# A change to a kernel

A Trainium2 kernel in raw Bass. Each change is traced through the code before it is run; then its result is given, and at the end why.

## The inputs

From the reference program:

~~~python
kernel_name = 'mk_seq_preln_d1_jaxref_r2_d8caa2'
_drawn_inputs = setup_inputs
def setup_inputs(seed: int=0):
    np.random.seed(seed)
    _w = jnp.asarray
    def _L0_attn_setup():
        import jax, jax.numpy as jnp
        import numpy as np
        EMBED_DIM = 512
        NUM_HEADS = 16
        HEAD_DIM = EMBED_DIM // NUM_HEADS
        FEATURE_EPS = 1e-06
        DEN_EPS = 1e-06
        key = jax.random.key(seed)
        k_x, k_qw, k_qb, k_ow, k_ob = jax.random.split(key, 5)
        b, l = (2, 1024)
        x = jax.random.normal(k_x, (b, l, EMBED_DIM), dtype=jnp.float32)
        s = 1.0 / np.sqrt(EMBED_DIM)
        qkv_w = jax.random.uniform(k_qw, (3 * EMBED_DIM, EMBED_DIM), minval=-s, maxval=s, dtype=jnp.float32)
        qkv_b = jax.random.uniform(k_qb, (3 * EMBED_DIM,), minval=-s, maxval=s, dtype=jnp.float32)
        out_w = jax.random.uniform(k_ow, (EMBED_DIM, EMBED_DIM), minval=-s, maxval=s, dtype=jnp.float32)
        out_b = jax.random.uniform(k_ob, (EMBED_DIM,), minval=-s, maxval=s, dtype=jnp.float32)
        return {'x': x, 'qkv_w': qkv_w, 'qkv_b': qkv_b, 'out_w': out_w, 'out_b': out_b}
    _L0_attn_in = _L0_attn_setup()
    def _L0_ffn_setup():
        import jax, jax.numpy as jnp
        import numpy as np
        EPS = 1e-05
        key = jax.random.key(seed)
        kx, kw, kb = jax.random.split(key, 3)
        B, S, K, N = (8, 4096, 512, 512)
        x = jax.random.normal(kx, (B, S, K), dtype=jnp.float32)
        W = jax.random.normal(kw, (N, K), dtype=jnp.float32) * 0.02
        weight_scale = jnp.maximum(jnp.max(jnp.abs(W), axis=1, keepdims=True) / 127.0, EPS)
        weight_int8 = jnp.clip(jnp.round(W / weight_scale), -128, 127).astype(jnp.int8)
        bias = jax.random.normal(kb, (N,), dtype=jnp.float32) * 0.01
        return {'x': x, 'weight_int8': weight_int8, 'weight_scale': weight_scale, 'bias': bias}
    _L0_ffn_in = _L0_ffn_setup()
    _d = {'L0_attn_x': _L0_attn_in['x'], 'L0_attn_qkv_w': _L0_attn_in['qkv_w'], 'L0_attn_qkv_b': _L0_attn_in['qkv_b'], 'L0_attn_out_w': _L0_attn_in['out_w'], 'L0_attn_out_b': _L0_attn_in['out_b'], 'L0_ffn_weight_int8': _L0_ffn_in['weight_int8'], 'L0_ffn_weight_scale': _L0_ffn_in['weight_scale'], 'L0_ffn_bias': _L0_ffn_in['bias']}
    _x0 = _d['L0_attn_x']
    _d['L0_attn_x'] = jax.random.normal(jax.random.fold_in(jax.random.key(seed), 1), (8, 1024, 512), dtype=_x0.dtype)
    del _x0
    return _d
def setup_inputs(seed=0):
    import zlib
    import numpy as np
    out = dict(_drawn_inputs(seed))
    spreads = {}
    factors = {'L0_attn_qkv_b': 3.677, 'L0_ffn_bias': 6.282}
    for name, (base, spread) in spreads.items():
        noise = np.random.default_rng([zlib.crc32(name.encode()), seed]).standard_normal(out[name].shape)
        drawn = base * np.exp(spread * noise) if base else spread * noise
        out[name] = jnp.asarray(drawn.astype(out[name].dtype))
    for name, factor in factors.items():
        out[name] = (out[name] * factor).astype(out[name].dtype)
    return out
~~~

## The kernel

This version passes the check below. Parts that the changes do not touch are left out, as marked.

~~~python
from contextlib import ExitStack
import numpy as np
import concourse.bass as bass
from concourse import mybir
ALU = mybir.AluOpType
ACT = mybir.ActivationFunctionType
AX = mybir.AxisListType
F32 = mybir.dt.float32
F32R = mybir.dt.float32r
BF16 = mybir.dt.bfloat16
F16 = mybir.dt.float16
I8 = mybir.dt.int8
I32 = mybir.dt.int32
P = 128
LN_EPS = 1e-05
FEATURE_EPS = 1e-06
# ... lines 17 to 22 left out
def build(nc, x, qkv_wt, qkv_b, qk_b, out_wt, out_b, ffn_wt, ffn_scale, ffn_bias, out):
    B, L, E = x.shape
    HEADS = 16
    D = E // HEADS
    EC = E // P
    CHUNK = P
    CB = L // CHUNK
    GROUP = 2
    GT = GROUP * CHUNK
    N = B * CB
    HG = HEADS // 4
    QK = 2 * HG
    VW = D + 1
    HB = HEADS // 2
# ... lines 37 to 43 stand in the diff
    SCORE_FACTOR = SCORE_TOP / (D * QK_TOP ** 2)
    x_t = x.rearrange("b (c p) e -> (b c) p e", p=P)
    out_t = out.rearrange("b (c p) e -> (b c) p e", p=P)
    x1_spill = nc.dram_tensor("x1_spill", (N, P, E), F32, kind="Internal").ap()
    def tile_of(dram, n):
        return dram[n] if isinstance(n, int) else dram[bass.ds(n, 1)].rearrange("a p e -> (a p) e")
    with ExitStack() as top:
        def sem(name):
            return top.enter_context(nc.semaphore(name))
        def buf(stack, name, shape, dt=F32):
            return stack.enter_context(nc.sbuf_tensor(name, shape, dt))
        ident = buf(top, "ident", [P, P])
        ident_bf = buf(top, "ident_bf", [P, P], BF16)
        all_stats = buf(top, "all_stats", [P, B, CB, 4])
        ffn_w = buf(top, "ffn_w", [P, EC, E], BF16)
# ... lines 59 to 65 stand in the diff
        x_loaded = [sem(f"x_loaded{i}") for i in range(CB)]
        x1_stored = [sem(f"x1_stored{i}") for i in range(CB)]
        qk_hi_done = sem("qk_hi_done")
        qk_lo_done = sem("qk_lo_done")
        stacked = [sem("keys_stacked"), sem("queries_stacked")]
        ln_stats = sem("ln_stats")
# ... lines 72 to 74 left out
        ln_step = sem("ln_step")
        xn_ready = sem("xn_ready")
        xb_ready = sem("xb_ready")
        xt_ready = sem("xt_ready")
        xt_hi_done = sem("xt_hi_done")
# ... lines 80 to 85 stand in the diff
        sc_copied = sem("sc_copied")
        sc_low = sem("sc_low")
        masked = sem("masked")
        v_hi_done = sem("v_hi_done")
        v_lo_done = sem("v_lo_done")
# ... lines 91 to 94 left out
        power_step = sem("power_step")
        kn_ready = sem("kn_ready")
        kn_copied = sem("kn_copied")
# ... lines 98 to 112 left out
        def upto(b, c, per=1, k=None):
            return (b * CB + c) * per + (per if k is None else k)
        def upto_inner(b, c, per=1, k=None):
            return (b * (CB - 1) + c) * per + (per if k is None else k)
# ... lines 117 to 119 left out
                body(b, False, False)
            body(B - 1, False, True)
        with ExitStack() as one:
            w_hi = buf(one, "w_hi", [P, EC, 3 * E], F32R)
            w_lo = buf(one, "w_lo", [P, EC, 3 * E], F32R)
# ... lines 125 to 131 stand in the diff
            xn = buf(one, "xn", [P, GROUP, E])
            stats = buf(one, "stats", [P, GROUP, 6])
            mv = buf(one, "mv", [P, GROUP, 2])
            ve = buf(one, "ve", [P, GROUP])
            sq = buf(one, "sq", [P, GROUP])
# ... lines 137 to 141 left out
            xt_hi = buf(one, "xt_hi", [P, 2, EC, GT], F32R)
            xt_lo = buf(one, "xt_lo", [P, 2, EC, GT], F32R)
            q_t = buf(one, "q_t", [P, 2, HG, GT])
            k_t = buf(one, "k_t", [P, 2, HG, GT])
            v1 = buf(one, "v1", [P, 2, GROUP, HEADS, VW])
            v_hi = buf(one, "v_hi", [P, 2, GROUP, HEADS, VW], F16)
            v_lo = buf(one, "v_lo", [P, 2, GROUP, HEADS, VW], F16)
            am_hi = buf(one, "am_hi", [P, 4, HG, CHUNK], F16)
            am_lo = buf(one, "am_lo", [P, 4, HG, CHUNK], F16)
            qk_hi = buf(one, "qk_hi", [P, QK, GT], F16)
            qk_lo = buf(one, "qk_lo", [P, QK, GT], F16)
            stack = buf(one, "stack", [P, 2, 2, HEADS, GT], F16)
# ... lines 154 to 157 left out
            ffn_i8 = slab[0].bitcast(I32)[:, 0:E].rearrange("p (c n) -> p c n", c=EC)
            ones_bf = buf(one, "ones_bf", [P, P], BF16)
            sums = buf(one, "sums", [P, 4])
            bounds = buf(one, "bounds", [P, 4])
            largest = buf(one, "largest", [P, 3])
# ... lines 163 to 168 stand in the diff
            v_bias_scaled = buf(one, "v_bias_scaled", [P, E])
            kn = buf(one, "kn", [P, HG, P])
            state = buf(one, "state", [P, HG, 4, VW])
            den = buf(one, "den", [P, 2, HB])
            rden = buf(one, "rden", [P, 2, HB])
            attn = buf(one, "attn", [P, HEADS, D])
# ... lines 175 to 178 left out
            def bank(name, shape):
                return one.enter_context(nc.psum_tensor(name, shape, F32))
            unit = bank("unit", [P, 2, 512])
            sc = bank("sc", [P, 2, HG, CHUNK])
# ... lines 183 to 185 left out
            UNITS = [[("xt", 0)] + [("qk", i) for i in range(2, QK)],
                     [("xt", 1), ("v", 0), ("v", 1), ("qk", 0), ("qk", 1)]]
            order = UNITS[0] + UNITS[1]
            unit_bank = {u: n % 2 for n, u in enumerate(order)}
            assert len(order) % 2 == 0
            def projections_of(c, last):
                units = [(c // GROUP + (2 if u in UNITS[1] and u[0] == "qk" else 1), u) for u in UNITS[c % GROUP][1:]]
                return [(g, u) for g, u in units if not (last and g >= CB // GROUP)]
# ... lines 194 to 196 left out
            def _(sp):
# ... lines 198 to 217 left out
                def stack_parts(b, g, kq):
                    units = slice(kq * HG, (kq + 1) * HG)
                    sp.wait_ge(qk_lo_done, upto(b, GROUP * g, QK // GROUP, (kq + 1) * HG))
                    for s, part in enumerate(((qk_hi, qk_hi, qk_lo), (qk_hi, qk_lo, qk_hi))[kq]):
                        for r in range(4):
                            sp.dma_start(stack[s * D:(s + 1) * D, g % 2, kq, r * HG:(r + 1) * HG, :],
                                         part[r * D:(r + 1) * D, units, :]).then_inc(stacked[kq], 16)
# ... lines 225 to 227 left out
                def body(b, first, last):
                    for c in range(CB):
                        if not (last and c // GROUP + 1 >= CB // GROUP):
                            stack_parts(b, c // GROUP + 1, c % GROUP)
                        move_x(b, c, first, last)
                def move_x(b, c, first, last):
# ... lines 234 to 236 left out
                    if last and c > 0:
# ... lines 238 to 247 left out
            def _(pool):
                pool.memset(ident[:, :], 0.0).then_inc(pool_consts, 1)
                pool.memset(state[:, :, :, :], 0.0).then_inc(pool_consts, 1)
                pool.memset(v1[:, :, :, :, :], 1.0).then_inc(pool_consts, 1)
                pool.memset(ones_bf[:, :], 1.0).then_inc(pool_consts, 1)
                pool.wait_ge(pool_consts, 4)
                pool.affine_select(out=ident[:, :], in_=ident[:, :], compare_op=ALU.not_equal, fill=1.0,
                                   base=0, pattern=[[-1, P]], channel_multiplier=1).then_inc(pool_consts, 1)
                def add_bias(b, c):
# ... lines 257 to 268 stand in the diff
                            pool.wait_ge(sc_low, upto(b, c, 4, r + 1))
                            pool.nop(nofuse=True)
                            for am in (am_hi, am_lo):
                                ins = pool.affine_select(out=am[:, r, :, :], in_=am[:, r, :, :], compare_op=ALU.is_ge,
                                                         fill=0.0, base=0, pattern=[[0, HG], [1, CHUNK]],
                                                         channel_multiplier=-1)
                            ins.then_inc(masked, 1)
                            if r == 1:
# ... lines 277 to 282 stand in the diff
                last_user = [None, None]
                def take_bank(b, kind, c, i):
                    n = unit_bank[(kind, c % GROUP if kind == "xt" else i)]
                    if last_user[n]:
                        was, wc, wi = last_user[n]
                        if was == "xt":
                            pe.wait_ge(xt_lo_done, upto(b, wc))
                        elif was == "qk":
                            pe.wait_ge(qk_done, upto(b, wc, QK // GROUP, wi + 1))
                        else:
                            pe.wait_ge(v_done, upto(b, wc))
                    last_user[n] = (kind, c, i)
                    return unit[:, n, :]
# ... lines 296 to 301 left out
                def project_qk(b, g, i):
                    f = ((i + HG) % QK) * P
                    dst = take_bank(b, "qk", GROUP * g, i)
# ... lines 305 to 307 left out
                    for n, (k, wp, xp) in enumerate(terms):
                        mm = pe.matmul(dst[:, 0:GT], wp[:, k, f:f + P], xp[:, g % 2, k, :],
                                       start=(n == 0), stop=(n == len(terms) - 1))
                    mm.then_inc(qk_ready, 1)
                def project_v(b, g, j):
                    dst = take_bank(b, "v", GROUP * g + j, j)
                    terms = [(k, wp, xp) for k in range(EC) for wp, xp in ((w_hi, xt_hi), (w_lo, xt_hi), (w_hi, xt_lo))]
                    for n, (k, wp, xp) in enumerate(terms):
                        mm = pe.matmul(dst, xp[:, g % 2, k, j * P:(j + 1) * P], wp[:, k, 2 * E:3 * E],
                                       start=(n == 0), stop=(n == len(terms) - 1))
                    mm.then_inc(v_ready, 1)
                def project(b, g, u):
                    (project_qk if u[0] == "qk" else project_v)(b, g, u[1])
                def place(c):
                    return (c // GROUP) % 2, slice(c % GROUP * P, (c % GROUP + 1) * P)
                def scores(b, c, r, first):
                    par, at = place(c)
# ... lines 325 to 330 left out
                    for g in range(HG):
                        h = r * HG + g
                        mm = pe.matmul(sc[:, r % 2, g, :], stack[0:3 * D, par, 0, h, at], stack[0:3 * D, par, 1, h, at],
                                       start=True, stop=True)
                    mm.then_inc(sc_ready, 1)
                def transpose_attn(b, c):
                    pe.wait_ge(attn_ready, upto(b, c, 2))
                    if c % CB < CB - 1:
                        pe.wait_ge(kn_copied, upto_inner(b, c))
# ... lines 340 to 343 left out
                def project_out(b, c):
                    pe.wait_ge(at_lo_done, upto(b, c))
                    terms = [(k, wp, xp) for k in range(EC) for wp, xp in ((wo_hi, at_hi), (wo_lo, at_hi), (wo_hi, at_lo))]
                    for n, (k, wp, xp) in enumerate(terms):
                        mm = pe.matmul(misc[:, :], xp[:, k, :], wp[:, k, :], start=(n == 0), stop=(n == len(terms) - 1))
                    mm.then_inc(op_ready, 1)
                def transpose_keys(b, c, first):
                    par, at = place(c)
                    if not (first and c == 0):
                        pe.wait_ge(x1_ready, upto(b, c - 1))
                    for g in range(HG):
                        mm = pe.transpose(misc[:, g * P:(g + 1) * P], k_t[:, par, g, at], ident[:, :])
                    mm.then_inc(kn_ready, 1)
                def outputs(b, c, half, first):
                    par, at = place(c)
# ... lines 359 to 364 left out
                    if c > 0:
                        pe.wait_ge(s_updated, upto_inner(b, c - 1, 2, half + 1))
                        for i in range(2):
                            g = 2 * half + i
                            pe.matmul(o[:, half, i * 4 * VW:(i + 1) * 4 * VW], q_t[:, par, g, at],
# ... lines 370 to 380 left out
                def keys_values(b, c, half, first):
                    par, _at = place(c)
                    if half == 0:
                        pe.wait_ge(kn_copied, upto_inner(b, c))
                    if not (first and c == 0 and half == 0):
                        pe.wait_ge(s_updated, upto_inner(b, c, 2, half))
                    for i in range(2):
                        g = 2 * half + i
                        mm = pe.matmul(st[:, i * 4 * VW:(i + 1) * 4 * VW], kn[:, g, :],
                                       v1[:, par, c % GROUP, 4 * g:4 * g + 4, :].rearrange("p h w -> p (h w)"),
                                       start=True, stop=True)
                    mm.then_inc(st_ready, 1)
                pe.wait_ge(pool_consts, 5)
                for c in range(GROUP):
                    transpose_x(0, c)
                for i in range(EC + 1):
                    pe.wait_ge(squares_ready, i + 1)
                    rows = P if i < EC else 1
                    for n, dst in enumerate(sum_banks):
# ... lines 400 to 403 left out
                for u in [("qk", i) for i in range(QK)] + [("v", j) for j in range(GROUP)]:
                    project(0, 0, u)
                for c in range(GROUP, AHEAD):
                    transpose_x(0, c)
                for i in range(2):
                    project(0, 1, ("qk", i))
                def body(b, first, last):
                    if not first:
                        for i in range(2):
                            last_user[unit_bank[("qk", i)]] = ("qk", GROUP, i)
                    for c in range(CB):
                        todo = projections_of(c, last)
                        def projections(n):
                            for g, u in todo[:n]:
                                project(b, g, u)
                            del todo[:n]
                        if not (last and c >= CB - AHEAD):
                            transpose_x(b, c + AHEAD)
# ... lines 422 to 425 left out
                        projections(2 if c % GROUP == 0 else 1)
                        scores(b, c, 2, first)
                        scores(b, c, 3, first)
                        if c % GROUP == 1:
                            projections(1)
                        if not (first and c == 0):
                            project_out(b, c - 1)
                        projections(1)
# ... lines 434 to 436 left out
                        if c % GROUP == 0:
                            projections(1)
# ... lines 439 to 441 left out
                        projections(len(todo))
# ... lines 443 to 448 left out
            def _(act):
                consts = [(qk_bias[:, :], qk_b),
# ... lines 451 to 453 left out
                for s, (dst, src) in zip(consts_loaded, consts):
                    act.dma_start(dst, src).then_inc(s, 16)
                def ln_root(b, g):
                    act.wait_ge(ln_var, b * (CB // GROUP) + g + 1)
                    act.activation(sq[:, :], ve[:, :], ACT.Sqrt).then_inc(ln_sqrt, 1)
                def split_x(b, c):
                    act.wait_ge(xt_ready, upto(b, c))
# ... lines 461 to 471 stand in the diff
                                   ACT.Copy).then_inc(v_hi_done, 1)
                def copy_scores(b, c, r, first):
                    if r == 0 and not (first and c == 0):
                        act.wait_ge(o_ready, upto(b, c - 1, 2))
                    act.wait_ge(sc_ready, upto(b, c, 4, r + 1))
                    act.activation(am_hi[:, r, :, :], sc[:, r % 2, :, :], ACT.Copy, scale=SCORE_FACTOR).then_inc(sc_copied, 1)
                def split_attn(b, c):
                    act.wait_ge(at_ready, upto(b, c))
                    act.activation(at_hi[:, :, :], misc[:, :].rearrange("p (c n) -> p c n", c=EC),
                                   ACT.Copy).then_inc(at_hi_done, 1)
# ... lines 482 to 484 left out
                for i in range(EC):
                    act.wait_ge(w_loaded[i % 2], 16 * (i // 2 + 1))
                    if i >= 2:
                        act.wait_ge(sums_ready, i - 1)
                    act.activation(w_hi[:, i, :], stage[:, i % 2, :], ACT.Copy).then_inc(w_hi_done, 1)
                    act.activation(squares[:, i % 2, :], stage[:, i % 2, :], ACT.Square).then_inc(squares_ready, 1)
                act.wait_ge(consts_loaded[3], 16)
                act.wait_ge(sums_ready, EC - 1)
# ... lines 493 to 501 stand in the diff
                                   ACT.Copy).then_inc(w_hi_done, 1)
# ... lines 503 to 508 stand in the diff
                    for c in range(CB):
# ... lines 510 to 534 stand in the diff
                            act.dma_start(ffn_i8, ffn_wt.rearrange("(c p) n -> p c n", p=P)).then_inc(consts_loaded[6], 16)
                        if last and c == CB - 1:
                            act.wait_ge(consts_loaded[6], 16)
                            act.activation(ffn_w[:, :, :], ffn_i8.bitcast(I8), ACT.Copy).then_inc(ffn_w_ready, 1)
                batches(act, body)
                split_attn(B - 1, CB - 1)
            @block.vector
            def _(dve):
                def ln_moments(b, g, first):
                    for j in range(GROUP):
                        c = GROUP * g + j
                        dve.wait_ge(x_loaded[c % CB], (b + c // CB + 1) * 16)
                        dve.bn_stats(stats[:, j, :], xs[:, c % CB, :]).then_inc(ln_stats, 1)
                    for j in range(GROUP):
                        dve.wait_ge(ln_stats, upto(b, GROUP * g + j))
                        dve.nop(nofuse=True)
                        dve.bn_aggr(mv[:, j, :], stats[:, j, :]).then_inc(ln_mv, 1)
                    dve.wait_ge(ln_mv, upto(b, GROUP * g + 1))
                    dve.tensor_scalar(ve[:, :], mv[:, :, 1], LN_EPS, None, ALU.add).then_inc(ln_var, 1)
                def ln_normalise(b, g):
# ... lines 555 to 558 left out
                    dve.tensor_tensor(t0[:, :], r0[:, :], r0[:, :], ALU.mult).then_inc(ln_step, 1)
                    dve.wait_ge(ln_step, n * LN_STEPS + 2)
                    dve.tensor_tensor(t1[:, :], t0[:, :], ve[:, :], ALU.mult).then_inc(ln_step, 1)
                    dve.wait_ge(ln_step, n * LN_STEPS + 3)
                    dve.tensor_scalar(t2[:, :], t1[:, :], -0.5, 1.5, ALU.mult, ALU.add).then_inc(ln_step, 1)
                    dve.wait_ge(ln_step, n * LN_STEPS + 4)
                    dve.tensor_tensor(rstd[:, :], r0[:, :], t2[:, :], ALU.mult).then_inc(ln_step, 1)
                    dve.wait_ge(ln_step, n * LN_STEPS + 5)
                    for j in range(GROUP):
                        c = GROUP * g + j
                        if not (isinstance(b, int) and b * CB + c < GROUP):
                            dve.wait_ge(xt_ready, upto(b, c - GROUP))
                        dve.tensor_scalar(xn[:, j, :], xs[:, c % CB, :], mv[:, j, 0:1], rstd[:, j:j + 1],
                                          ALU.subtract, ALU.mult).then_inc(xn_ready, 1)
                def split_x(b, c):
                    par, at = (c // GROUP) % 2, slice(c % GROUP * P, (c % GROUP + 1) * P)
# ... lines 575 to 599 stand in the diff
                                             in1=am_hi[:, r, :, :], op0=ALU.mult, op1=ALU.subtract).then_inc(sc_low, 1)
                def split_attn(b, c):
                    dve.wait_ge(at_hi_done, upto(b, c))
                    dve.tensor_tensor(at_lo[:, :, :], misc[:, :].rearrange("p (c n) -> p c n", c=EC),
                                      at_hi[:, :, :].bitcast(F32), ALU.subtract).then_inc(at_lo_done, 1)
                def residual(b, c):
                    dve.wait_ge(op_ready, upto(b, c))
                    dve.wait_ge(xb_ready, upto(b, c))
                    dve.tensor_tensor(xs[:, c % CB, :], misc[:, :], xs[:, c % CB, :], ALU.add).then_inc(x1_ready, 1)
# ... lines 609 to 620 left out
                def den_max(b, c, half):
                    dve.wait_ge(o_ready, upto(b, c, 2, half + 1))
                    dve.tensor_scalar(den[:, half, :], o[:, half, 0:HB * VW].rearrange("p (h w) -> p h w", w=VW)[:, :, D],
                                      den_eps[:, 0:1], v_scale[:, 0:1], ALU.max, ALU.mult).then_inc(den_ready, 1)
# ... lines 625 to 627 left out
                def normalise(b, c, half, first):
# ... lines 629 to 631 left out
                    dve.tensor_tensor(attn[:, half * HB:(half + 1) * HB, :],
                                      o[:, half, 0:HB * VW].rearrange("p (h w) -> p h w", w=VW)[:, :, 0:D],
                                      rden[:, half, :].unsqueeze(2).to_broadcast([P, HB, D]), ALU.mult).then_inc(attn_ready, 1)
                def add_to_state(b, c, half):
                    dve.wait_ge(st_ready, upto_inner(b, c, 2, half + 1))
                    if c > 0:
                        dve.wait_ge(s_updated, upto_inner(b, c - 1, 2, half + 1))
                    for r in range(4):
                        own = state[D * r:D * (r + 1), 2 * half:2 * half + 2, r, :]
                        new = st[D * r:D * (r + 1), 0:8 * VW].rearrange("p (g h w) -> p g h w", g=2, h=4)[:, :, r, :]
                        if c == 0:
                            ins = dve.tensor_copy(own, new)
                        else:
                            ins = dve.tensor_tensor(own, new, own, ALU.add)
# ... lines 646 to 669 stand in the diff
                    ins.then_inc(power_step, 1)
                    dve.wait_ge(power_step, n[0])
                dve.wait_ge(bounds_ready, 1)
                step(dve.tensor_scalar(largest[:, 0:2], bounds[:, 0:2], FEATURE_EPS, None, ALU.add))
                step(dve.tensor_scalar(largest[:, 2:3], bounds[:, 2:3], SMALLEST, None, ALU.max))
                step(dve.tensor_scalar(powers[:, :].bitcast(I32), largest[:, :].bitcast(I32), EXPONENT_BITS, None, ALU.bitwise_and))
                step(dve.reciprocal(inverse[:, :], powers[:, :]))
# ... lines 677 to 692 stand in the diff
                                      wo_hi[:, 2 * h:2 * h + 2, :].bitcast(F32), ALU.subtract).then_inc(w_lo_done, 1)
                ln_moments(0, 2, True)
# ... lines 695 to 711 stand in the diff
                        split_scores(b, c, 0)
                        split_scores(b, c, 1)
                        if not (first and c == 0):
# ... lines 715 to 744 stand in the diff
                        normalise(b, c, 1, first)
                        if c < CB - 1:
# ... lines 747 to 753 stand in the diff
                            split_qk(b, g, (4, 5))
                batches(dve, body)
                split_attn(B - 1, CB - 1)
                residual(B - 1, CB - 1)
                x1_moments(B - 1, CB - 1)
                keep_stats(B - 1)
        with ExitStack() as two:
# ... lines 761 to 815 left out
            def _(sp):
                for t in range(LEAD):
                    sp.dma_start(x1[:, t, :], x1_spill[t]).then_inc(x1_loaded[t], 16)
                def body(i, first, last):
                    for t in range(RING):
                        if not (last and t + LEAD >= RING):
# ... lines 822 to 828 left out
            def _(pool):
                pool.wait_ge(row_max_ready, 1)
                pool.wait_ge(consts_loaded[5], 16)
                pool.partition_all_reduce(all_max[:, :], row_max[:, :], P, bass.bass_isa.ReduceOp.max).then_inc(all_max_ready, 1)
                def body(i, first, last):
                    for t in range(RING):
# ... lines 835 to 837 left out
                        pool.tensor_tensor(x1b[:, t % 4, :], x1[:, t, :], fb_row[:, :], ALU.add).then_inc(x1b_ready, 1)
                rounds(pool, body)
            @block2.tensor
            def _(pe):
# ... lines 842 to 856 left out
                def body(i, first, last):
# ... lines 858 to 864 left out
            def _(act):
                act.dma_start(fb_row[:, :], ffn_bias.partition_broadcast(P)).then_inc(consts_loaded[5], 16)
                act.dma_start(dq_row[:, :], ffn_scale.rearrange("n a -> (n a)").partition_broadcast(P)).then_inc(consts_loaded[4], 16)
# ... lines 868 to 870 left out
                def fetch(i, first):
# ... lines 872 to 874 left out
                    act.activation(cur[:, :, :], src, ACT.Copy).then_inc(cur_ready, 1)
                    act.wait_ge(cur_ready, i + 1)
                def scale_tile(i, t, first):
# ... lines 878 to 880 left out
                    act.activation(u[:, t % 4, :], x1[:, t, :], ACT.Identity, bias=cur[:, 1, t:t + 1],
                                   scale=cur[:, 0, t:t + 1]).then_inc(u_ready, 1)
                def copy_transposed(i, t, first):
# ... lines 884 to 886 left out
                    act.activation(xq_t[:, t % 2, :, :], tp[t % 2][:, 0:EC, :], ACT.Copy).then_inc(xq_t_ready, 1)
# ... lines 888 to 891 left out
                def body(i, first, last):
# ... lines 893 to 907 left out
            def _(dve):
# ... lines 909 to 913 left out
                def step(ins):
                    n[0] += 1
                    ins.then_inc(step2, 1)
                dve.wait_ge(batch_stats, B)
                step(dve.tensor_scalar(ve_all[:, :], col(1), LN_EPS, None, ALU.add))
                step(dve.tensor_tensor(above[:, :], col(2), col(0), ALU.subtract))
                step(dve.tensor_tensor(below[:, :], col(0), col(3), ALU.subtract))
                after()
                step(dve.tensor_tensor(far[:, :], above[:, :], below[:, :], ALU.max))
                dve.wait_ge(root_ready, 1)
                step(dve.reciprocal(r0_all[:, :], sq_all[:, :]))
                after()
                step(dve.tensor_tensor(t0_all[:, :], r0_all[:, :], r0_all[:, :], ALU.mult))
                after()
                step(dve.tensor_tensor(t1_all[:, :], t0_all[:, :], ve_all[:, :], ALU.mult))
                after()
                step(dve.tensor_scalar(t2_all[:, :], t1_all[:, :], -0.5, 1.5, ALU.mult, ALU.add))
                after()
                step(dve.tensor_tensor(rstd_all[:, :], r0_all[:, :], t2_all[:, :], ALU.mult))
                after()
                step(dve.tensor_tensor(absmax[:, :], far[:, :], rstd_all[:, :], ALU.mult))
# ... lines 935 to 937 left out
                step(dve.tensor_scalar(x_scale[:, :], all_max[:, :], 1.0 / INT8_MAX, SCALE_EPS, ALU.mult, ALU.max))
                after()
                step(dve.reciprocal(inv_scale[:, :], x_scale[:, :]))
                after()
                scale_of = affine[:, :, 0, :]
                dve.tensor_scalar(scale_of, rstd_all[:, :].rearrange("p (b c) -> p b c", b=B), inv_scale[:, 0:1], None,
                                  ALU.mult).then_inc(affine_ready, 1)
                dve.wait_ge(affine_ready, 1)
                dve.scalar_tensor_tensor(out=affine[:, :, 1, :], in0=all_stats[:, :, :, 0], scalar=-1.0, in1=scale_of,
                                         op0=ALU.mult, op1=ALU.mult).then_inc(affine_ready, 1)
                dve.wait_ge(consts_loaded[4], 16)
                dve.tensor_scalar(dq[:, :], dq_row[:, :], x_scale[:, 0:1], None, ALU.mult).then_inc(dq_ready, 1)
                def quantise(i, t, first):
# ... lines 951 to 953 left out
                    dve.tensor_scalar(xq[:, t % 4, :], u[:, t % 4, :], ROUND_MAGIC, ROUND_MAGIC, ALU.add, ALU.subtract
                                      ).then_inc(xq_ready, 1)
                def scale_back(i, t, first):
# ... lines 957 to 959 left out
                    dve.tensor_tensor(y[:, t % 4, :], acc[t % 4][:, :], dq[:, :], ALU.mult).then_inc(y_ready, 1)
                def add_residual(i, t, first):
# ... lines 962 to 965 left out
                    dve.tensor_tensor(res[:, t % RING, :], y[:, t % 4, :], x1b[:, t % 4, :], ALU.add).then_inc(res_ready, 1)
                dve.wait_ge(dq_ready, 1)
                BACK = 2
                def body(i, first, last):
# ... lines 970 to 980 left out
def kernel(L0_attn_x, L0_attn_qkv_w, L0_attn_qkv_b, L0_attn_out_w, L0_attn_out_b, L0_ffn_weight_int8,
# ... lines 982 to 985 left out
    E = L0_attn_x.shape[-1]
# ... lines 987 to 998 left out
    ins = [nc.dram_tensor(name, a.shape, mybir.dt.from_np(a.dtype), kind="ExternalInput").ap() for name, a in arrays.items()]
    out = nc.dram_tensor("out", arrays["x"].shape, F32, kind="ExternalOutput").ap()
# ... lines 1001 to 1003 left out
~~~

## The check

Each version is built for the chip and then run in the instruction-level simulator with its race detector on. The run must end, and the outputs must be finite and agree with the reference within bounds. A version can fail by a data race, a semaphore race, a deadlock, NaN or inf, wrong values, a read of memory that it has not written, or a refusal by the build. The simulator fills memory that was never written with NaN and refuses most reads of bytes that still belong to an earlier tile.

## Change 1, to the kernel above

~~~diff
--- before.py
+++ after.py
@@ -37,7 +37,7 @@
     AHEAD = 2 * GROUP
     STACK_DMAS = 12
     LN_STEPS = 5
-    POWER_STEPS = 9
+    POWER_STEPS = 13
     QK_TOP = 2.0 ** 14
     V_TOP = 2.0 ** 14
     SCORE_TOP = 2.0 ** 13
@@ -59,7 +59,6 @@
         w_loaded = [sem(f"w_loaded{i}") for i in range(2)]
         consts_loaded = [sem(f"const_loaded{i}") for i in range(7)]
         pool_consts = sem("pool_consts")
-        bias_ready = sem("bias_ready")
         w_hi_done = sem("w_hi_done")
         w_lo_done = sem("w_lo_done")
         ffn_w_ready = sem("ffn_w_ready")
@@ -80,6 +79,7 @@
         xt_lo_done = sem("xt_lo_done")
         qk_ready = sem("qk_ready")
         qk_done = sem("qk_done")
+        q_eps_done = sem("q_eps_done")
         v_ready = sem("v_ready")
         v_done = sem("v_done")
         sc_ready = sem("sc_ready")
@@ -125,7 +125,7 @@
             wo_hi = buf(one, "wo_hi", [P, EC, E], F32R)
             wo_lo = buf(one, "wo_lo", [P, EC, E], F32R)
             qk_bias = buf(one, "qk_bias", [P, QK])
-            qk_bias_eps = buf(one, "qk_bias_eps", [P, QK])
+            qk_bias_scaled = buf(one, "qk_bias_scaled", [P, QK])
             v_bias = buf(one, "v_bias", [P, E])
             o_bias = buf(one, "o_bias", [P, E])
             xs = buf(one, "xs", [P, CB, E])
@@ -163,6 +163,8 @@
             powers = buf(one, "powers", [P, 3])
             inverse = buf(one, "inverse", [P, 3])
             qk_scale = buf(one, "qk_scale", [P, 2])
+            eps_scaled = buf(one, "eps_scaled", [P, 2])
+            kn_eps = buf(one, "kn_eps", [P, 1])
             a_scale = buf(one, "a_scale", [P, 1])
             v_scale = buf(one, "v_scale", [P, 1])
             den_eps = buf(one, "den_eps", [P, 1])
@@ -257,12 +259,21 @@
                     pool.wait_ge(xn_ready, upto(b, c))
                     pool.tensor_tensor(xs[:, c % CB, :], xs[:, c % CB, :], o_bias[:, :], ALU.add).then_inc(xb_ready, 1)
                 pool.wait_ge(consts_loaded[2], 16)
-                for c in range(AHEAD):
+                for c in range(GROUP):
                     add_bias(0, c)
+                def add_eps(b, g):
+                    for i in range(HG):
+                        pool.wait_ge(qk_done, upto(b, GROUP * g, QK // GROUP, HG + i + 1))
+                        pool.nop(nofuse=True)
+                        pool.tensor_scalar(q_t[:, g % 2, i, :], q_t[:, g % 2, i, :], eps_scaled[:, 0:1], None, ALU.add
+                                           ).then_inc(q_eps_done, 1)
                 def split_values(b, c):
                     at = (slice(None), (c // GROUP) % 2, c % GROUP)
                     pool.wait_ge(v_hi_done, upto(b, c))
                     pool.tensor_tensor(v_lo[at], v1[at], v_hi[at], ALU.subtract).then_inc(v_lo_done, 1)
+                add_eps(0, 0)
+                for c in range(GROUP, AHEAD):
+                    add_bias(0, c)
                 def body(b, first, last):
                     for c in range(CB):
                         for r in range(4):
@@ -277,6 +288,8 @@
                                 split_values(b, c)
                         if not (last and c >= CB - AHEAD):
                             add_bias(b, c + AHEAD)
+                        if c % GROUP == 0 and not (last and c // GROUP + 1 >= CB // GROUP):
+                            add_eps(b, c // GROUP + 1)
                 batches(pool, body)
             @block.tensor
             def _(pe):
@@ -461,11 +474,21 @@
                     act.activation(xt_hi[:, (c // GROUP) % 2, :, c % GROUP * P:(c % GROUP + 1) * P],
                                    unit[:, unit_bank[("xt", c % GROUP)], :].rearrange("p (c n) -> p c n", c=EC),
                                    ACT.Copy).then_inc(xt_hi_done, 1)
+                def features(b, g, i):
+                    f = (i + HG) % QK
+                    act.wait_ge(qk_ready, upto(b, GROUP * g, QK // GROUP, i + 1))
+                    act.activation((k_t if i < HG else q_t)[:, g % 2, i % HG, :], unit[:, unit_bank[("qk", i)], 0:GT], ACT.Relu,
+                                   bias=qk_bias_scaled[:, f:f + 1],
+                                   scale=(qk_scale[:, 1:2] if i < HG else qk_scale[:, 0:1])).then_inc(qk_done, 1)
                 def split_qk(b, g, units):
                     for i in units:
-                        act.wait_ge(qk_done, upto(b, GROUP * g, QK // GROUP, i + 1))
-                        act.activation(qk_hi[:, i, :], (k_t if i < HG else q_t)[:, g % 2, i % HG, :], ACT.Copy,
-                                       scale=(qk_scale[:, 1:2] if i < HG else qk_scale[:, 0:1])).then_inc(qk_hi_done, 1)
+                        if i < HG:
+                            act.wait_ge(qk_done, upto(b, GROUP * g, QK // GROUP, i + 1))
+                            act.activation(qk_hi[:, i, :], k_t[:, g % 2, i, :], ACT.Identity, bias=eps_scaled[:, 1:2]
+                                           ).then_inc(qk_hi_done, 1)
+                        else:
+                            act.wait_ge(q_eps_done, upto(b, GROUP * g, HG // GROUP, i - HG + 1))
+                            act.activation(qk_hi[:, i, :], q_t[:, g % 2, i - HG, :], ACT.Copy).then_inc(qk_hi_done, 1)
                 def split_values(b, c):
                     act.wait_ge(v_done, upto(b, c))
                     act.activation(v_hi[:, (c // GROUP) % 2, c % GROUP, :, :], v1[:, (c // GROUP) % 2, c % GROUP, :, :],
@@ -493,9 +516,15 @@
                 act.activation(squares[0:1, EC % 2, :], bias_row, ACT.Square).then_inc(squares_ready, 1)
                 act.wait_ge(sums_read, 3)
                 act.activation(bounds[:, 0:3], sums[:, 0:3], ACT.Sqrt, scale=2.0 * E * 1.01).then_inc(bounds_ready, 1)
+                act.wait_ge(power_step, POWER_STEPS)
+                for i in range(2):
+                    features(0, 0, i)
                 ln_root(0, 1)
-                act.wait_ge(power_step, POWER_STEPS)
-                split_qk(0, 0, range(QK))
+                for i in range(2, QK):
+                    features(0, 0, i)
+                    if i < 6:
+                        split_qk(0, 0, (i - 2,))
+                split_qk(0, 0, range(4, QK))
                 for h in range(2):
                     act.wait_ge(w_loaded[h], 16 * (EC // 2 + 1))
                     act.activation(wo_hi[:, 2 * h:2 * h + 2, :], stage[:, h, 0:2 * E].rearrange("p (c n) -> p c n", c=2),
@@ -503,6 +532,8 @@
                 ln_root(0, 2)
                 for c in range(GROUP, AHEAD):
                     split_x(0, c)
+                for i in range(2):
+                    features(0, 1, i)
                 act.wait_ge(pool_consts, 5)
                 act.activation(ident_bf[:, :], ident[:, :], ACT.Copy).then_inc(ffn_w_ready, 1)
                 def body(b, first, last):
@@ -510,25 +541,36 @@
                         if not (last and c >= CB - AHEAD):
                             split_x(b, c + AHEAD)
                         more = not (last and c // GROUP + 1 >= CB // GROUP)
+                        todo = [(g, u[1]) for g, u in projections_of(c, last) if u[0] == "qk"]
+                        def next_features(n):
+                            for g, i in todo[:n]:
+                                features(b, g, i)
+                            del todo[:n]
                         copy_scores(b, c, 0, first)
                         copy_scores(b, c, 1, first)
+                        if not (first and c == 0):
+                            split_attn(b, c - 1)
                         if c % GROUP == 0:
                             for j in range(GROUP):
                                 split_values(b, c + j)
-                        if not (first and c == 0):
-                            split_attn(b, c - 1)
+                        if c % GROUP == 0:
+                            next_features(2)
                         if more:
                             split_qk(b, c // GROUP + 1, (6, 7) if c % GROUP == 1 else (0, 1))
                         copy_scores(b, c, 2, first)
                         copy_scores(b, c, 3, first)
                         if more and c % GROUP == 0:
                             split_qk(b, c // GROUP + 1, (2, 3))
+                        if c % GROUP == 0:
+                            next_features(1)
                         if c % GROUP == 1 and not (last and c // GROUP + 3 >= CB // GROUP):
                             ln_root(b, c // GROUP + 3)
                         if c < CB - 1:
                             act.wait_ge(kn_ready, upto_inner(b, c))
                             act.activation(kn[:, :, :], misc[:, :].rearrange("p (g n) -> p g n", g=HG),
-                                           ACT.Copy, scale=a_scale[:, 0:1]).then_inc(kn_copied, 1)
+                                           ACT.Identity, bias=kn_eps[:, 0:1], scale=SCORE_FACTOR).then_inc(kn_copied, 1)
+                        next_features(1)
+                        next_features(len(todo))
                         if more and c % GROUP == 0:
                             split_qk(b, c // GROUP + 1, (4, 5))
                         if last and c == CB - 2:
@@ -575,25 +617,21 @@
                     dve.wait_ge(xt_hi_done, upto(b, c))
                     dve.tensor_tensor(xt_lo[:, par, :, at], unit[:, unit_bank[("xt", c % GROUP)], :].rearrange("p (c n) -> p c n", c=EC),
                                       xt_hi[:, par, :, at].bitcast(F32), ALU.subtract).then_inc(xt_lo_done, 1)
-                def finish_projection(b, g, u):
-                    kind, i = u
-                    if kind == "qk":
-                        f = (i + HG) % QK
-                        dve.wait_ge(qk_ready, upto(b, GROUP * g, QK // GROUP, i + 1))
-                        dve.tensor_scalar((k_t if i < HG else q_t)[:, g % 2, i % HG, :], unit[:, unit_bank[u], 0:GT],
-                                          qk_bias_eps[:, f:f + 1], FEATURE_EPS, ALU.add, ALU.max).then_inc(qk_done, 1)
-                    else:
-                        dve.wait_ge(v_ready, upto(b, GROUP * g + i))
-                        dve.scalar_tensor_tensor(out=v1[:, g % 2, i, :, 0:D], in0=unit[:, unit_bank[u], :].rearrange("p (h d) -> p h d", h=HEADS),
-                                                 scalar=v_scale[:, 0:1], in1=v_bias_scaled[:, :].rearrange("p (h d) -> p h d", h=HEADS),
-                                                 op0=ALU.mult, op1=ALU.add).then_inc(v_done, 1)
+                def finish_values(b, g, i):
+                    dve.wait_ge(v_ready, upto(b, GROUP * g + i))
+                    dve.scalar_tensor_tensor(out=v1[:, g % 2, i, :, 0:D],
+                                             in0=unit[:, unit_bank[("v", i)], :].rearrange("p (h d) -> p h d", h=HEADS),
+                                             scalar=v_scale[:, 0:1], in1=v_bias_scaled[:, :].rearrange("p (h d) -> p h d", h=HEADS),
+                                             op0=ALU.mult, op1=ALU.add).then_inc(v_done, 1)
                 def split_qk(b, g, units):
                     for i in units:
                         dve.wait_ge(qk_hi_done, upto(b, GROUP * g, QK // GROUP, i + 1))
-                        dve.scalar_tensor_tensor(out=qk_lo[:, i, :], in0=(k_t if i < HG else q_t)[:, g % 2, i % HG, :],
-                                                 scalar=(qk_scale[:, 1:2] if i < HG else qk_scale[:, 0:1]),
-                                                 in1=qk_hi[:, i, :], op0=ALU.mult, op1=ALU.subtract
-                                                 ).then_inc(qk_lo_done, 1)
+                        if i < HG:
+                            dve.scalar_tensor_tensor(out=qk_lo[:, i, :], in0=k_t[:, g % 2, i, :], scalar=eps_scaled[:, 1:2],
+                                                     in1=qk_hi[:, i, :], op0=ALU.add, op1=ALU.subtract).then_inc(qk_lo_done, 1)
+                        else:
+                            dve.tensor_tensor(qk_lo[:, i, :], q_t[:, g % 2, i - HG, :], qk_hi[:, i, :], ALU.subtract
+                                              ).then_inc(qk_lo_done, 1)
                 def split_scores(b, c, r):
                     dve.wait_ge(sc_copied, upto(b, c, 4, r + 1))
                     dve.scalar_tensor_tensor(out=am_lo[:, r, :, :], in0=sc[:, r % 2, :, :], scalar=SCORE_FACTOR,
@@ -646,24 +684,15 @@
                     ins.then_inc(s_updated, 1)
                 ln_moments(0, 0, True)
                 ln_normalise(0, 0)
-                dve.wait_ge(consts_loaded[0], 16)
-                dve.tensor_scalar(qk_bias_eps[:, :], qk_bias[:, :], FEATURE_EPS, None, ALU.add).then_inc(bias_ready, 1)
                 for c in range(GROUP):
                     split_x(0, c)
                 for i in range(EC):
                     dve.wait_ge(w_hi_done, i + 1)
                     dve.tensor_tensor(w_lo[:, i, :], stage[:, i % 2, :], w_hi[:, i, :].bitcast(F32), ALU.subtract
                                       ).then_inc(w_lo_done, 1)
-                dve.wait_ge(bias_ready, 1)
-                dve.wait_ge(pool_consts, 5)
-                for i in range(2):
-                    finish_projection(0, 0, ("qk", i))
                 dve.wait_ge(sums_ready, EC + 1)
                 for n, src in enumerate(sum_banks):
                     dve.tensor_reduce(sums[:, n:n + 1], src, AX.X, ALU.max).then_inc(sums_read, 1)
-                for i in range(2, 4):
-                    finish_projection(0, 0, ("qk", i))
-                ln_moments(0, 1, True)
                 n = [0]
                 def step(ins):
                     n[0] += 1
@@ -677,16 +706,21 @@
                 step(dve.tensor_scalar(qk_scale[:, :], inverse[:, 0:2], QK_TOP, None, ALU.mult))
                 step(dve.tensor_scalar(v_scale[:, :], inverse[:, 2:3], V_TOP, None, ALU.mult))
                 step(dve.tensor_scalar(a_scale[:, :], inverse[:, 0:1], inverse[:, 1:2], SCORE_TOP / D, ALU.mult, ALU.mult))
+                step(dve.tensor_scalar(eps_scaled[:, :], qk_scale[:, :], FEATURE_EPS, None, ALU.mult))
+                step(dve.tensor_scalar(kn_eps[:, :], eps_scaled[:, 1:2], SCORE_FACTOR, None, ALU.mult))
+                dve.wait_ge(consts_loaded[0], 16)
+                for k, at in enumerate((slice(0, HG), slice(HG, QK))):
+                    step(dve.tensor_scalar(qk_bias_scaled[:, at], qk_bias[:, at], qk_scale[:, k:k + 1], None, ALU.mult))
                 step(dve.tensor_scalar(den_eps[:, :], a_scale[:, :], DEN_EPS, None, ALU.mult))
                 dve.wait_ge(consts_loaded[1], 16)
                 step(dve.tensor_scalar(v_bias_scaled[:, :], v_bias[:, :], v_scale[:, 0:1], None, ALU.mult))
                 assert n[0] == POWER_STEPS
-                for i in range(4, QK):
-                    finish_projection(0, 0, ("qk", i))
+                ln_moments(0, 1, True)
                 ln_normalise(0, 1)
                 split_qk(0, 0, range(QK))
+                dve.wait_ge(pool_consts, 5)
                 for j in range(GROUP):
-                    finish_projection(0, 0, ("v", j))
+                    finish_values(0, 0, j)
                 for h in range(2):
                     dve.wait_ge(w_hi_done, EC + h + 1)
                     dve.tensor_tensor(wo_lo[:, 2 * h:2 * h + 2, :], stage[:, h, 0:2 * E].rearrange("p (c n) -> p c n", c=2),
@@ -695,17 +729,10 @@
                 for c in range(GROUP, AHEAD):
                     split_x(0, c)
                 ln_normalise(0, 2)
-                for i in range(2):
-                    finish_projection(0, 1, ("qk", i))
                 def body(b, first, last):
                     for c in range(CB):
                         g = c // GROUP + 1
                         more = not (last and g >= CB // GROUP)
-                        todo = projections_of(c, last)
-                        def projections(n):
-                            for to, u in todo[:n]:
-                                finish_projection(b, to, u)
-                            del todo[:n]
                         next_ln = c % GROUP == 1 and not (last and g + 2 >= CB // GROUP)
                         if not (last and c >= CB - AHEAD):
                             split_x(b, c + AHEAD)
@@ -715,30 +742,26 @@
                             split_attn(b, c - 1)
                         if more:
                             split_qk(b, g, (6, 7) if c % GROUP == 1 else (0, 1))
-                        projections(2 if c % GROUP == 0 else 1)
+                        if more and c % GROUP == 1:
+                            finish_values(b, g, 0)
                         split_scores(b, c, 2)
                         split_scores(b, c, 3)
+                        if next_ln:
+                            ln_moments(b, g + 2, first)
+                        if more and c % GROUP == 1:
+                            finish_values(b, g, 1)
+                        if not (first and c == 0):
+                            residual(b, c - 1)
                         if more and c % GROUP == 0:
                             split_qk(b, g, (2, 3))
                         if next_ln:
-                            ln_moments(b, g + 2, first)
-                        if c % GROUP == 1:
-                            projections(1)
-                        if not (first and c == 0):
-                            residual(b, c - 1)
-                        if next_ln:
                             ln_normalise(b, g + 2)
-                        if c % GROUP == 1 and c < CB - 1 and todo:
-                            dve.wait_ge(kn_ready, upto_inner(b, c))
-                        projections(1)
                         if c % GROUP == 0 and not (first and c == 0):
                             x1_moments(b, c - 1)
                             if c == 0:
                                 keep_stats(b - 1)
                         den_max(b, c, 0)
                         den_reciprocal(b, c, 0)
-                        if c % GROUP == 0:
-                            projections(1)
                         normalise(b, c, 0, first)
                         den_max(b, c, 1)
                         den_reciprocal(b, c, 1)
@@ -747,7 +770,6 @@
                             add_to_state(b, c, 0)
                         if c % GROUP == 1:
                             x1_moments(b, c - 1)
-                        projections(len(todo))
                         if c < CB - 1:
                             add_to_state(b, c, 1)
                         if more and c % GROUP == 0:
~~~

### Trace

1. The diff, in order.
   - Constants and semaphores: POWER_STEPS goes 9 to 13; `bias_ready` goes and `q_eps_done` comes.
   - Buffers: `qk_bias_scaled` replaces `qk_bias_eps`; `eps_scaled` [P,2] and `kn_eps` [P,1] are new.
   - Pool: `add_eps` adds epsilon to `q_t` in place, once in the prologue and at even c; `add_bias` for chunks 2 and 3 moves behind it.
   - ACT: `features` evacuates the qk units from `unit` into `k_t`/`q_t` with Relu; `split_qk`, the prologue order, the body order and the `kn` affine change.
   - DVE: `finish_projection` shrinks to `finish_values`; `split_qk` drops its scale; four power steps are added; the removed waits are `qk_ready`, `bias_ready` and `kn_ready`; `ln_moments`, `residual` and `split_qk(2,3)` are reordered.

2. Step count. `largest` takes 2, then `powers`, `inverse`, `qk_scale`, `v_scale`, `a_scale` make 7. `eps_scaled` and `kn_eps` make 9, the bias loop 11, `den_eps` 12 and `v_bias_scaled` 13. The assert holds. Each step is followed by `dve.wait_ge(power_step, n[0])`, so reading `eps_scaled` for `kn_eps` is safe.

3. Arithmetic. Before, the value was max(x+b+eps, eps), which is relu(x+b)+eps. Now Relu gives s·relu(x+b), and s·eps is added by Pool for q and by the Identity bias for k. For i<HG, f is 4..7 and the scale is `qk_scale[:,1:2]`; the bias loop scales columns 4..7 with k=1, so they match. The product q_t·kn was q·k·inv0·inv1·SCORE_TOP/D. Now it is (q·inv0·QK_TOP)(k·inv1·QK_TOP)·SCORE_TOP/(D·QK_TOP²), the same. `kn_eps` is s_k·eps·SCORE_FACTOR, which is right for an affine that scales first. `qk_lo` for k is (k_t+eps)−hi, consistent with `qk_hi`.

4. Operands. ACT reads PSUM `unit` and writes SBUF, with [P,1] scale and bias. Pool touches only `q_t` and `eps_scaled`, both SBUF, so the Trainium skill's PSUM page, which bars GpSimd from PSUM, is respected. New DVE operands start at partition 0. Growth is a few bytes.

5. First writers. ACT reads `qk_bias_scaled`, `eps_scaled` and `kn_eps` after `act.wait_ge(power_step, POWER_STEPS)`. Pool's first read of `eps_scaled` follows `qk_done` ≥ 5, which ACT raises after that wait. `qk_bias` is covered by `consts_loaded[0]`, now waited on before the bias steps. The v1 memset is covered by `pool_consts` ≥ 5 before `finish_values`.

6. Prologue, is there a cycle? PE's qk0 and qk1 fill banks 0 and 1; qk2 (bank 1) waits `qk_done` 2. ACT does features 0 and 1 after step 13, which needs only `sums_read`, `bounds_ready` and loads. `ln_root(0,1)` needs `ln_var` 2, from DVE's `ln_moments(0,1)` right after the steps. ACT then alternates features 2..5 with splits 0..3, does 6 and 7, then splits 4..7 on `q_eps_done` 1..4. Pool's `add_bias` for chunks 0 and 1 needs only `ln_normalise(0,0)` and the `o_bias` load; its `add_eps(0,0)` then waits `qk_done` 5..8. All supplied. v0 (bank 0) waits qk7, v1 (bank 1) waits qk6, both done by ACT. The transposes of chunks 2 and 3 wait for `v_done`, and features(0,1,0) waits `qk_ready` 9, which PE raises after `xt_lo_done` 4. No cycle.

7. Counts. `q_eps_done` rises 4 per group; `upto(b, 2g, 2, k)` is (8b+2g)·2+k, with g=1,k=1 giving 5, the next value. `qk_done` order stays qk0,qk1 at odd c for group c//2+2, then qk2..7 at c+1. ACT's even list is consumed 2,1,1,2 and the odd list 1,1.

8. Is overwriting `k_t` safe without the removed `kn_ready` wait? At c=1 features(b,2,0) writes `k_t[:,0,0]`, while `transpose_keys(b,1)` reads parity 0. ACT's odd-c features stand after `act.wait_ge(kn_ready, upto_inner(b, c))`, so the transpose has completed. At c=7 there is no transpose; the one for c=6 was already waited on. DVE's `qk_lo` read of that slot is ordered through `qk_lo_done`, the stack DMA, PE's scores and `sc_ready`, provided the scores wait for `stacked`; those lines are left out. The writer moved behind a wait that ACT already had.

9. `q_t` overwrite at even c. Features(b,g,4..7) writes parity g%2, last read by PE at c−1. `copy_scores` r=0 waits `o_ready` for both halves of c−1, so those reads are over. Pool's earlier in-place write was followed by ACT's own `q_eps_done` wait. For b>0, c=0 the same wait covers chunk 7. Closed.

10. Does anyone read `q_t` before epsilon lands? ACT's copy waits on `q_eps_done`; DVE waits `qk_hi_done`; PE's outputs follow the stacked queries, which SP sends after `qk_lo_done`. The chain is transitive.

11. `unit` banks. The order list puts qk0 in bank 0, qk1 in 1, v0 in 0, v1 in 1. Every reuse waits on `qk_done`, `v_done` or `xt_lo_done`, raised by the instruction that read the bank last. Within an `xt` unit DVE's read waits on `xt_hi_done`, so ACT and DVE do not read one bank together.

12. Body cycle, even c. ACT needs qk2 and qk3, projected before scores 2; qk3's bank 0 needs `xt_lo_done` for chunk c+4, which DVE's leading `split_x` gives. qk4 stands before the key transpose in PE order. ACT's last `split_qk(4,5)` needs Pool, which needs `sc_low` r=3, `xn_ready` of c+4 (normalised in iteration c−1) and `qk_done` through qk5. DVE now waits for no qk unit while PE produces those, and reaches `split_qk(4,5)` only after its state updates. `split_attn` moved ahead of `split_values`, and its `at_ready` must precede `project_out` in PE. PE's lines around 422 to 448 are left out, but their waits are unchanged.

13. Body cycle, odd c. `split_qk(6,7)` finds its epsilon from the previous iteration. `finish_values` v0 needs qk7 done, v1 needs `xt_lo_done` of c+4. `ln_moments` precedes ACT's `ln_root`; `residual` still precedes the misc transpose via `x1_ready`. In the last batch at c=5 the filter keeps v0 and v1 for group 3 and drops qk of group 4; `more` gives the same. At c=7, b=0 the v waits are `upto(0,8)` and `upto(0,9)`, as on PE.

14. `qk_hi` is single buffered. Its rewrite at c=2(g−1) follows `copy_scores` of that chunk, whose scores need the group's stack DMAs. Slot use of `sq` and `ve` between ACT and DVE is still serialised by `ln_var` and `ln_sqrt`.

15. Forecast: a pass. The riskiest new access is ACT's early write of k_t units 0 and 1 at odd c, closed by the `kn_ready` wait before `next_features(1)`. The in-place epsilon on Pool is closed by `q_eps_done`. Remaining doubt lies in the PE lines left out.

Verdict before the run: it passes the check (chance of passing: 87 in 100).

### Result

The version passed the check.

## Why change 1 passed

A near version deadlocked:

~~~text
DeadlockException: Deadlock detected!
simulate(): machine quiescent with 27 timeline(s) still parked — deadlock:
  core 0 I-133: parked on SemWait { wait: SyncWait { sync_type: semaphore, id: 130, ant_name: Some("qk_lo_done"), wait_mode: sem_ge_imm, wait_value: Some(20), wait_reg: None }, receive_overhead_ns: 0 }
  core 0 I-1983: parked on SemWait { wait: SyncWait { sync_type: semaphore, id: 171, ant_name: Some("x1_ready"), wait_mode: sem_ge_imm, wait_value: Some(2), wait_reg: None }, receive_overhead_ns: 29 }
[cut]
~~~

From that version to this one:

~~~diff
--- before.py
+++ after.py
@@ -265,4 +265,5 @@
                     for i in range(HG):
                         pool.wait_ge(qk_done, upto(b, GROUP * g, QK // GROUP, HG + i + 1))
+                        pool.nop(nofuse=True)
                         pool.tensor_scalar(q_t[:, g % 2, i, :], q_t[:, g % 2, i, :], eps_scaled[:, 0:1], None, ALU.add
                                            ).then_inc(q_eps_done, 1)
@@ -548,9 +549,9 @@
                         copy_scores(b, c, 0, first)
                         copy_scores(b, c, 1, first)
+                        if not (first and c == 0):
+                            split_attn(b, c - 1)
                         if c % GROUP == 0:
                             for j in range(GROUP):
                                 split_values(b, c + j)
-                        if not (first and c == 0):
-                            split_attn(b, c - 1)
                         if c % GROUP == 0:
                             next_features(2)
@@ -559,4 +560,6 @@
                         copy_scores(b, c, 2, first)
                         copy_scores(b, c, 3, first)
+                        if more and c % GROUP == 0:
+                            split_qk(b, c // GROUP + 1, (2, 3))
                         if c % GROUP == 0:
                             next_features(1)
@@ -568,6 +571,4 @@
                                            ACT.Identity, bias=kn_eps[:, 0:1], scale=SCORE_FACTOR).then_inc(kn_copied, 1)
                         next_features(1)
-                        if more and c % GROUP == 0:
-                            split_qk(b, c // GROUP + 1, (2, 3))
                         next_features(len(todo))
                         if more and c % GROUP == 0:
@@ -746,6 +747,4 @@
                         split_scores(b, c, 2)
                         split_scores(b, c, 3)
-                        if more and c % GROUP == 0:
-                            split_qk(b, g, (2, 3))
                         if next_ln:
                             ln_moments(b, g + 2, first)
@@ -754,4 +753,6 @@
                         if not (first and c == 0):
                             residual(b, c - 1)
+                        if more and c % GROUP == 0:
+                            split_qk(b, g, (2, 3))
                         if next_ln:
                             ln_normalise(b, g + 2)
~~~

The riskiest place is the order around the key transpose at even chunks. PE's `transpose_keys` waits on `x1_ready`, which DVE's `residual(b, c - 1)` raises. ACT waits on `kn_ready` before it copies the keys.

Here ACT runs `split_qk(b, c // GROUP + 1, (2, 3))` straight after `copy_scores(b, c, 3, first)`, ahead of `kn_ready`. DVE runs its own `(2, 3)` split after `residual`. Neither side holds up the transpose.

The near version had both the other way. At c = 2, b = 0:
- DVE's `split_qk(b, g, (2, 3))` waits for `qk_hi_done` 19, then 20, before `residual(0, 1)`.
- ACT raises those only after `kn_ready`.
- PE's transpose waits for `upto(0, 1)` = 2 on `x1_ready`, which that residual gives.

The message fits: I-1983 is parked on `x1_ready` 2, likely PE. I-133 is parked on `qk_lo_done` 20, SP's wait for group 2's keys (8·2 + 4). Chunk 0 escapes, since PE skips the `x1_ready` wait there.

The kernel before the change also split `(2, 3)` on DVE ahead of `residual`; ACT's place ahead of `kn_ready` protected it.

The deciding rule comes from the code: each engine's stream waits in program order, so the waits must form no cycle. Either move alone seems to cut this cycle; not run.

On a chip. No chip run of this version is shown, and a pass in the simulator leaves that open.

The trace in hindsight. The forecast was right, but no step tested the ordering that the near version broke. Steps 12 and 13 came closest, with the body cycles and "`residual` still precedes the misc transpose via `x1_ready`" for odd chunks.

Step 12 is false in "DVE now waits for no qk unit while PE produces those": at even c, DVE's `(2, 3)` split waits for `qk_hi_done`, 19 and 20 at c = 2, which depend on `features` of units 2 and 3. Its position against `residual` and `kn_ready` was never traced.

Step 8 rested on left-out score waits. Step 12 rested on left-out PE lines for the place of the key transpose. The pass settles those doubts for the simulator only.

To carry over. When an evacuation moves from one engine to another and paired split stages are reordered, check each consumer wait placed before `residual` against the producer's position relative to `kn_ready`, at the first chunk where the reordered split runs and PE really waits on `x1_ready`.
